# A change to a kernel

A Trainium2 kernel in raw Bass. Each change is traced through the code before it is run; then its result is given, and at the end why.

## The inputs

The reference program's inputs, by name, type and shape:

~~~text
x: float32 [8, 128, 128]
ctx_1024: float32 [8, 120, 128]
L0_attn_Wqkv: float32 [384, 128]
L0_attn_Wg: float32 [16, 128]
L0_attn_bg: float32 [16]
L0_attn_Wb: float32 [16, 128]
L0_attn_bb: float32 [16]
L0_attn_Wout: float32 [128, 128]
L0_xattn_Wq: float32 [128, 128]
L0_xattn_bq: float32 [128]
L0_xattn_Wk: float32 [128, 128]
L0_xattn_bk: float32 [128]
L0_xattn_Wv: float32 [128, 128]
L0_xattn_bv: float32 [128]
L0_xattn_Wo: float32 [128, 128]
L0_xattn_bo: float32 [128]
L0_ffn_W1: float32 [128, 512]
L0_ffn_b1: float32 [512]
L0_ffn_quantum_phases: float32 [512]
L0_ffn_quantum_weights_real: float32 [512]
L0_ffn_quantum_weights_imag: float32 [512]
L0_ffn_W2: float32 [512, 128]
L0_ffn_b2: float32 [128]
L1_attn_W_in: float32 [128, 512]
L1_attn_b_in: float32 [512]
L1_attn_W_x: float32 [256, 32]
L1_attn_b_x: float32 [32]
L1_attn_W_dt: float32 [256, 256]
L1_attn_b_dt: float32 [256]
L1_attn_W_out: float32 [256, 128]
L1_attn_b_out: float32 [128]
L1_attn_A_log: float32 [256, 16]
L1_attn_D_param: float32 [256]
L1_xattn_gamma_media: float32 [128]
L1_xattn_beta_media: float32 [128]
L1_xattn_gamma_lat: float32 [128]
L1_xattn_beta_lat: float32 [128]
L1_xattn_Wq: float32 [128, 1024]
L1_xattn_bq: float32 [1024]
L1_xattn_Wkv: float32 [128, 2048]
L1_xattn_bkv: float32 [2048]
L1_xattn_Wo: float32 [1024, 128]
L1_xattn_bo: float32 [128]
L1_ffn_W_r: float32 [128, 128]
L1_ffn_W_k: float32 [128, 128]
L1_ffn_W_v: float32 [128, 128]
L1_ffn_mu_r: float32 [128]
L1_ffn_mu_k: float32 [128]
~~~

## The kernel

This version passes the check below. Parts that the changes do not touch are left out, as marked.

~~~python
from contextlib import ExitStack
import numpy as np
import concourse.bass as bass
from concourse import mybir
F32 = mybir.dt.float32
BF16 = mybir.dt.bfloat16
ALU = mybir.AluOpType
ACT = mybir.ActivationFunctionType
AX = mybir.AxisListType
P = 128
B, T, D = 8, 128, 128
BT = B * T
HB = B // 2
# ... lines 14 to 17 left out
TC = 120
NM = TC // 16
NK = NM * 16
FF = 512
NF = FF // P
DI = 256
NH = DI // P
# ... lines 25 to 29 left out
PI_F = float(np.nextafter(np.float32(np.pi), np.float32(0)))
ROUND = 1.5 * 2.0 ** 23
# ... lines 32 to 57 left out
def columns(pack):
    at, out = 0, {}
# ... lines 60 to 63 left out
def decoder(nc, first, x, early, context, fold, late, rows, out):
    with ExitStack() as ctx:
        sems = {}
        def S(name):
            name = RIDES[name][0] if name in RIDES else name
            if name not in sems:
                sems[name] = ctx.enter_context(nc.semaphore(name))
            return sems[name]
# ... lines 72 to 81 left out
        def W(name):
            pack, at, w = where[name]
            return tiles[pack][:, at:at + w]
        row_in = sb("rows_in", [P, len(ROWS), D])
        pick = sb("pick_wide", [3 * 2 * NS, NS, P], BF16)
        ident = W("ident")
        xrow = sb("xrow", [P, 2, B, D])
        xres = sb("xres", [P, B, D])
        xcol = sb("xcol", [P, B, T])
# ... lines 91 to 114 left out
        ps = ctx.enter_context(nc.psum_tensor("ps", [P, 8 * BANK], F32))
        PARTS = [(0, HB), (HB, B - 1), (B - 1, B)]
        ORDER = [(1, 0), (1, 1), (2, 0), (2, 1), (3, 0), (3, 1), (4, 0), (4, 1), (5, 0), (6, 0), (5, 1), (5, 2), (6, 1), (6, 2)]
        def normed(n, k=B):
            if n in (4, 7):
                return 3 * B + k + (HB if n == 7 else 0) + (HB if k > HB else 0)
            if n == 5 and k > HB or n == 6 and k <= HB:
                return 5 * B + HB + k
            return {1: 0, 2: B, 3: 2 * B, 5: 5 * B, 6: 6 * B}[n] + k
# ... lines 124 to 132 left out
        def bank(k, n=1):
            return ps[:, k * BANK:(k + n) * BANK]
# ... lines 135 to 138 left out
        A = Arena()
# ... lines 140 to 142 left out
        A.at = 0
        sub_t = A(NC * 2 * DH * C)
        solved = A.at
        A.at = 0
        u_terms = A(2 * C * DH * (DH + 1)).rearrange("p (n i t j) -> p n i t j", n=2, t=C, i=DH)
        s_terms = A(2 * DH * DH * (C + 1)).rearrange("p (n i j t) -> p n i j t", n=2, i=DH, j=DH)
        A.at = max(A.at, solved)
# ... lines 150 to 153 left out
        A.at = end
# ... lines 155 to 169 left out
        NR = NC // 2
# ... lines 171 to 185 left out
        A = Arena()
# ... lines 187 to 193 left out
        A = Arena()
# ... lines 195 to 197 left out
        dtu = A(NH * BT).rearrange("p (n t) -> p n t", n=NH)
# ... lines 199 to 213 left out
        s3_ang = arena[:, hist_at:hist_at + NF * BT].rearrange("p (n t) -> p n t", n=NF)
        s3_t = c_wide.rearrange("p n t -> p (n t)").rearrange("p (n t) -> p n t", n=2)
# ... lines 216 to 279 left out
        def _(sp):
# ... lines 281 to 297 left out
            for b, end in PARTS:
                sp.wait_ge(S("normed"), normed(6, end))
                sp.dma_start(out[b:end].rearrange("b t c -> t b c"), xrow[:, 0, b:end]).then_inc(S("stored"), 16)
            sp.wait_ge(S("stored"), len(PARTS) * 16)
        @block.vector
        def _(ve):
# ... lines 304 to 309 left out
            def then(ins):
                step(ins)
                join()
            tt, stt, ts = nc.vector.tensor_tensor, nc.vector.scalar_tensor_tensor, nc.vector.tensor_scalar
            def landed(n, g, k):
                ve.wait_ge(S("projected"), (n - 1) * B + (g + 1) * HB)
                statistics(half(g), landing(g, k))
                ts(veps[:, g * HB:(g + 1) * HB], mv[:, g * HB:(g + 1) * HB, 1], EPS, None, ALU.add).then_inc(S("var"), 1)
# ... lines 318 to 334 left out
            def norm_finish(n, part, batches, src, dst):
                ve.wait_ge(S("rstd"), halves(n, part))
                for b in batches:
                    ts(dst[:, b], src[b], mv[:, b, 0:1], rstd[:, b:b + 1],
                       ALU.subtract, ALU.mult).then_inc(S("normed"), 1)
                ve.wait_ge(S("normed"), normed(n, batches[-1] + 1))
# ... lines 341 to 353 left out
            ts(cveps[0:TC], cmv[0:TC, :, 1], EPS, None, ALU.add).then_inc(S("ctx_var"), 1)
            for n in range(2):
# ... lines 356 to 358 left out
                nc.vector.tensor_reduce(norm2[n], square[:, n * T * DH:(n + 1) * T * DH].rearrange("p (t j) -> p t j", j=DH),
                                        AX.X, ALU.add).then_inc(S("square_sum"), 1)
                ve.wait_ge(S("square_sum"), n + 1)
                ts(norm2[n], norm2[n], 1e-24, None, ALU.max).then_inc(S("floored"), 1)
            for n, dst in ((0, K), (1, Q)):
                h = slice(n * T, (n + 1) * T)
                if n:
                    ve.wait_ge(*after("ctx_root", 1))
                    then(nc.vector.reciprocal(crstd[0:TC], crstd[0:TC]))
                    stt(cmean_rstd[0:TC], cmv[0:TC, :, 0], -1.0, crstd[0:TC], ALU.mult, ALU.mult).then_inc(S("ctx_rstd"), 1)
# ... lines 369 to 383 left out
            at, rows_k = 0, []
            for t in range(1, C):
                n = NC * t * DH
                rows_k.append(gram_k[:, at:at + n].rearrange("p (c i j) -> p c i j", i=t, j=DH))
                at += n
# ... lines 389 to 391 left out
            for t in range(1, C):
                step(nc.vector.tensor_reduce(low[:, :, t, 0:t], rows_k[t - 1], AX.X, ALU.add))
# ... lines 394 to 413 left out
            rows_i = [slice(0, DH // 2), slice(DH // 2, DH)]
            HI = DH // 2
            for c in range(NC):
# ... lines 417 to 421 left out
                if c:
# ... lines 423 to 428 left out
                    for g, h in enumerate(rows_i):
                        half_join(g)
                        nc.vector.tensor_reduce(U[:, c, h], ut[:, h], AX.X, ALU.add).then_inc(S("u_ready"), 1)
                if c + 1 < NC:
# ... lines 433 to 438 left out
                    for g, h in enumerate(rows_i):
                        half_join(g)
                        nc.vector.tensor_reduce(state[:, c + 1, h], st[:, h], AX.X, ALU.add).then_inc(S("state_ready"), 1)
# ... lines 442 to 448 left out
            step(nc.vector.tensor_reduce(parts[:, 0], prod_s[:, :, c % NR].rearrange("p j t i -> p t i j"), AX.X, ALU.add))
            join()
            then(nc.vector.tensor_reduce(parts[:, 1], prod_a[:, :, c % NR].rearrange("p j t i -> p t i j"), AX.X, ALU.add))
            tt(osb.rearrange("p (i t) -> p t i", i=DH)[:, c * C:], parts[:, 0], parts[:, 1], ALU.add).then_inc(S("osb_last"), 1)
            def key_rows(n):
                ve.wait_ge(S("key0_mm"), n + 1)
                stt(key0[:, n * HB:(n + 1) * HB],
                    bank(n)[:, 0:HB * TC].rearrange("p (b t) -> p b t", b=HB)[:, :, 0:NK], W("bk0"),
                    W("mask_k").unsqueeze(1).to_broadcast([P, HB, NK]), ALU.add, ALU.mult).then_inc(S("key0"), 1)
# ... lines 458 to 463 left out
            def normal(n, g, k):
                norm_finish(n, g, half(g), landing(g, k), xrow[:, n % 2])
# ... lines 466 to 482 left out
            def shifted(g):
                h = slice(g * HB, (g + 1) * HB)
# ... lines 485 to 487 left out
                tt(s2e[:, h], sc.rearrange("p b (m h) -> p b m h", h=H), by_head(s2m, g),
                   ALU.subtract).then_inc(S("score0_shift"), 1)
            def probabilities(g):
                h = slice(g * HB, (g + 1) * HB)
                ve.wait_ge(S("exp0"), g + 1)
                then(nc.vector.tensor_reduce(s2d[:, h], s2e[:, h].rearrange("p b m h -> p b h m"), AX.X, ALU.add))
# ... lines 494 to 502 left out
            normal(2, 1, 3)
            def fraction(k):
                ve.wait_ge(S("angle"), 2 * (k + 1))
                if k >= 2:
                    ve.wait_ge(S("fraction"), k - 1)
                whole, turns = s3_t[:, k % 2], s3_ang[:, k]
                then(ts(whole, turns, ROUND, None, ALU.add))
                stt(turns, whole, ROUND, turns, ALU.subtract, ALU.subtract).then_inc(S("fraction"), 1)
            def gate3(k):
                ve.wait_ge(S("sine"), k + 1)
                for m in range(2):
                    f = 2 * (k % 2) + m
                    ang = s3_ang[:, k, m * 512:(m + 1) * 512]
                    stt(ang, ang, s3_cf[:, f:f + 1], bank(s3_banks[k] + m), ALU.mult, ALU.add).then_inc(S("gated"), 1)
            def rectified(k):
                for m in range(2):
# ... lines 519 to 531 stand in the diff
            ve.wait_ge(S("gated"), 2 * NF)
            rectified(2)
            rectified(3)
            def b_left(g):
                ve.wait_ge(S("xdbl"), g + 1)
                ve.wait_ge(S("bc_high"), g + 1)
                return tt(bc_r[32:64, cols(g)], bc_f[0:32, cols(g)], bc_parts[0:32, cols(g)], ALU.subtract)
            def b_low(g):
                tt(bc_parts[64:96, cols(g)], bc_r[32:64, cols(g)], bc_parts[32:64, cols(g)],
                   ALU.subtract).then_inc(S("bc_parts"), 1)
            h0 = cols(0)
            ve.wait_ge(S("dt_exp"), 1)
            then(ts(dtu[:, 0, h0], bank(4), 1.0, None, ALU.add))
            stt(dtu[:, 0, h0], dtu[:, 0, h0], 1.0, bank(4), ALU.subtract, ALU.subtract).then_inc(S("dt_lost"), 1)
            b_left(0).then_inc(S("bc_left"), 1)
            ve.wait_ge(S("bc_left"), 1)
            then(nc.vector.tensor_copy(bc_parts[32:64, h0], bc_r[32:64, h0]))
# ... lines 549 to 555 stand in the diff
            then(tt(dtu[:, 0, h0], dt[:, 0, h0], u4[:, 0, h0], ALU.mult))
            def drive_of(q):
                g, n, s = at_step(q)
                ve.wait_ge(S("b_mm"), q + 1)
                if s == 0 and q:
                    ve.wait_ge(S("dtu_ready"), q // NS)
                tt(chain(q), dtu[:, n, cols(g)], chain(q), ALU.mult).then_inc(S("drive"), 1)
            def scan_of(q):
                ve.wait_ge(S("fade"), q + 1)
                ve.wait_ge(S("drive"), q + 1)
                if q >= NBUF:
                    ve.wait_ge(S("read_out"), q - NBUF + 1)
                nc.vector.tensor_tensor_scan(hist[:, q % NBUF], fade[:, q % NFADE], chain(q), 0.0,
                                             ALU.mult, ALU.add).then_inc(S("scan"), 1)
            def gate_turned(m):
                ve.wait_ge(*after("y_back", m + 1))
                ve.wait_ge(S("gz"), m + 1)
                at = cols(m // 2)
                tt(yg[:, m % 2, at], y_back(m), gz[:, m % 2, at], ALU.mult).then_inc(S("y_gated"), 1)
            def variances(g):
                h = slice(g * HB, (g + 1) * HB)
                statistics(range(g * HB, (g + 1) * HB), sbuf_rows(0))
                ts(veps[:, h], mv[:, h, 1], EPS, None, ALU.add).then_inc(S("var"), 1)
            def normal4(g):
                norm_finish(4, g, range(g * HB, (g + 1) * HB), sbuf_rows(0), xrow[:, 0])
            def latents(g):
                ve.wait_ge(S("lat_rstd"), g + 1)
                for b in range(g * HB, (g + 1) * HB):
                    ts(kv_lat[:, b], xrow[:, 0, b], lat_rstd[:, b:b + 1], None, ALU.mult).then_inc(S("normed"), 1)
# ... lines 585 to 639 left out
            def add5(b):
# ... lines 641 to 643 left out
                tt(xrow[:, 1, b], out5_bank(b), xres[:, b], ALU.add).then_inc(S("y5_out"), 1)
            def stat5(b):
                ve.wait_ge(S("y5_out"), b + 1)
                then(nc.vector.bn_stats(stats[:, b], xrow[:, 1, b]))
                then(nc.vector.bn_aggr(mv[:, b], stats[:, b]))
                for first, last in PARTS:
                    if b == last - 1:
                        ts(veps[:, first:last], mv[:, first:last, 1], EPS, None, ALU.add).then_inc(S("var"), 1)
            def finish5(part):
                norm_finish(5, part, range(*PARTS[part]), sbuf_rows(1), xrow[:, 1])
            def gated_residual(part):
                first, last = PARTS[part]
                h = slice(first * T, last * T)
                ve.wait_ge(S("recept"), part + 1)
                ve.wait_ge(S("kv_mm"), last)
                then(stt(gate6[:, h], gate6[:, h], 1.0, bank(key6[part])[:, 0:(last - first) * T], ALU.add, ALU.mult))
                then(stt(xrow[:, 0, first:last], gate6[:, h].rearrange("p (b c) -> p b c", c=D), 0.5,
                         xrow[:, 1, first:last], ALU.mult, ALU.add))
            def variances6(part):
                first, last = PARTS[part]
                statistics(range(first, last), sbuf_rows(0))
                ts(veps[:, first:last], mv[:, first:last, 1], EPS, None, ALU.add).then_inc(S("var"), 1)
            def finish6(part):
                norm_finish(6, part, range(*PARTS[part]), sbuf_rows(0), xrow[:, 0])
# ... lines 668 to 704 left out
        def _(po):
# ... lines 706 to 711 left out
            def then(ins):
                step(ins)
                join()
            tt, ts = nc.gpsimd.tensor_tensor, nc.gpsimd.tensor_scalar
# ... lines 716 to 735 left out
            ts(bgcum, bgcum, -1.0, None, ALU.mult).then_inc(S("decayed"), 1)
# ... lines 737 to 744 left out
            at = 0
# ... lines 746 to 786 left out
            def residual(n, g, bias):
                h = slice(g * HB, (g + 1) * HB)
                po.wait_ge(S("normed"), normed(n - 1))
                tt(xres[:, h], xrow[:, (n - 1) % 2, h], bias.unsqueeze(1).to_broadcast([P, HB, D]),
                   ALU.add).then_inc(S("residual"), 1)
            def residual_half(n, g, bias):
                h = slice(g * HB, (g + 1) * HB)
                po.wait_ge(S("normed"), normed(n - 1, HB * (g + 1)))
                tt(xres[:, h], xrow[:, (n - 1) % 2, h], bias.unsqueeze(1).to_broadcast([P, HB, D]),
                   ALU.add).then_inc(S("residual"), 1)
# ... lines 797 to 806 left out
            ts(s3_th, s3_th, PI_F, -PI_F, ALU.min, ALU.max).then_inc(S("theta"), 1)
# ... lines 808 to 810 left out
            ts(s3_bias, s3_bias, 1 / TWO_PI, None, ALU.mult).then_inc(S("theta"), 1)
# ... lines 812 to 822 left out
            ts(s3_cf, s3_cf, 0.1, None, ALU.mult).then_inc(S("gate_factor"), 1)
# ... lines 824 to 830 left out
            for n in range(NH):
                ts(diag_d[:, n], ident, W("d_skip")[:, n:n + 1], None, ALU.mult).then_inc(S("diag_d"), 1)
# ... lines 833 to 839 left out
            def softplus(m, part):
# ... lines 841 to 853 left out
                if part == 4:
                    join()
                    po.wait_ge(S("dt_log"), m + 1)
                    tt(dt_of(m), dt_of(m), dt_l[:, m - 1], ALU.add).then_inc(S("dt"), 1)
# ... lines 858 to 868 left out
            def scaled_latents(g, part):
                h = slice(g * HB, (g + 1) * HB)
                if part == 0:
                    po.wait_ge(S("turned"), 3 * B + HB * (g + 1))
                    step(tt(kv_lat[:, h], kv_lat[:, h], row_in[:, ROWS.index("g_lat")].unsqueeze(1).to_broadcast([P, HB, D]), ALU.mult))
                else:
                    join()
                    tt(kv_lat[:, h], kv_lat[:, h], row_in[:, ROWS.index("be_lat")].unsqueeze(1).to_broadcast([P, HB, D]),
                       ALU.add).then_inc(S("kv_lat"), 1)
            for q in range(NQ - 1):
# ... lines 879 to 888 left out
                if q == NK4 + 9:
                    po.wait_ge(S("fold_bo_sum"), 1)
                    tt(fold_bo[:], fold_bo[:], row_in[:, ROWS.index("bo1")], ALU.add).then_inc(S("fold_bo"), 1)
# ... lines 892 to 911 left out
            ts(omm[:, 0:1], W("mu_k"), -1.0, 1.0, ALU.mult, ALU.add).then_inc(S("one_minus_mu"), 1)
            ts(omm[:, 1:2], W("mu_r"), -1.0, 1.0, ALU.mult, ALU.add).then_inc(S("one_minus_mu"), 1)
            po.wait_ge(S("one_minus_mu"), 2)
            for n, (w, mu) in enumerate((("w_k", "mu_k"), ("w_r", "mu_r"))):
                ts(w_now[:, n], W(w), W(mu), None, ALU.mult).then_inc(S("w_mixed"), 1)
                ts(w_prev[:, n], W(w), omm[:, n:n + 1], None, ALU.mult).then_inc(S("w_mixed"), 1)
# ... lines 918 to 924 left out
        def _(ac):
            act = nc.scalar.activation
            tables = [0]
            def table_of(function):
                if tables[0]:
                    ac.wait_ge(S("table"), tables[0])
                act(table[:], ident[:, 0:1], function, bias=float(function == ACT.Ln)).then_inc(S("table"), 1)
                tables[0] += 1
            def columns_out(n, g):
                ac.wait_ge(S("turned"), (n - 1) * B + HB * (g + 1))
                act(xcol[:, g * HB:(g + 1) * HB], turned_bank(n, g).rearrange("p (b t) -> p b t", b=HB),
                    ACT.Copy).then_inc(S("xcol"), 1)
            for b in range(0, B, 2):
                ac.wait_ge(S("qkv_mm"), b + 1)
                act(qkvt[:, :, b], bank(b)[:, 0:3 * D + 2 * H].rearrange("p (n h) -> p n h", h=H), ACT.Copy).then_inc(S("qkv_even"), 1)
# ... lines 940 to 953 left out
            act(k_ps, K, ACT.Copy).then_inc(S("k_ps"), 1)
            ac.wait_ge(S("w_start"), 1)
            ac.wait_ge(S("beta_v"), 1)
            act(w_ps[:, own], X[:, own, :, DH:], ACT.Copy).then_inc(S("w_ps"), 1)
            for g in range(2):
                ac.wait_ge(S("fold_qk_mm"), 4 * (g + 1))
                act(fold_qk[:, 4 * g:4 * g + 4], bank(6 + g).rearrange("p (h c) -> p h c", h=4), ACT.Copy).then_inc(S("fold_qk"), 1)
            ac.wait_ge(S("ctx_rstd"), 1)
            for b in range(B):
                act(kv_ctx[0:TC, b], kv_ctx[0:TC, b], ACT.Identity, bias=cmean_rstd[0:TC, b:b + 1],
                    scale=crstd[0:TC, b:b + 1]).then_inc(S("ctx_norm"), 1)
            ac.wait_ge(S("late_in"), 16)
            act(pick[:], W("pick")[0:96, 0:NS].unsqueeze(2).to_broadcast([96, NS, P]), ACT.Copy).then_inc(S("pick"), 1)
            ac.wait_ge(S("low_ready"), 1)
            ac.wait_ge(S("k_end"), 1)
            act(kend_ps, Kend.rearrange("p c t j -> p c j t"), ACT.Copy).then_inc(S("kend_ps"), 1)
            ac.wait_ge(S("cleared"), 4)
            at = 0
            for t in range(C):
                k, n = (6, at) if t < C - 1 else (7, 0)
                if t == C - 1:
                    ac.wait_ge(S("solved"), 1)
                    act(U[:, 0], v_ps[:, 0].rearrange("p t i -> p i t"), ACT.Copy).then_inc(S("u_first"), 1)
                    act(X[:, 1:NC - NP, :, 0:DH], v_ps[:, 1:NC - NP], ACT.Copy).then_inc(S("u_first"), 1)
                ac.wait_ge(S("att_mm"), 1 if t < C - 1 else 2)
                act(att[:, :, t, 0:t + 1], bank(k)[:, n:n + NC * (t + 1)].rearrange("p (c i) -> p c i", i=t + 1),
                    ACT.Copy).then_inc(S("att_raw"), 1)
                at += NC * (t + 1)
            def outputs_out(g):
                n = (NR - g) * C
                ac.wait_ge(S("o_mm"), NR * (g + 1) - g)
                act(osb.rearrange("p (i t) -> p i t", i=DH)[:, :, g * NR * C:g * NR * C + n],
                    bank(6 + g)[:, 0:n * DH].rearrange("p (t i) -> p i t", i=DH), ACT.Copy).then_inc(S("osb"), 1)
            for c in range(NC - 1):
# ... lines 988 to 991 left out
                if c == NC - NP - 1:
                    ac.wait_ge(S("solved_last"), 1)
                    act(w_ps[:, lent], X[:, lent, :, DH:], ACT.Copy).then_inc(S("w_ps"), 1)
                if c:
                    if c >= 3:
                        ac.wait_ge(S("u_ready"), 2 * (c - 2))
                    act(u_terms[:, c % 2, :, :, DH], X[:, c, :, 0:DH].rearrange("p t i -> p i t"), ACT.Copy).then_inc(S("u0_laid"), 1)
# ... lines 999 to 1001 left out
                act(s_terms[:, c % 2, :, :, C], state[:, c], ACT.Copy, scale=gcum[:, c, C - 1:C]).then_inc(S("s_laid"), 1)
            ac.wait_ge(S("u_ready"), 2 * (NC - 3))
            act(u_terms[:, (NC - 1) % 2, :, :, DH], X[:, NC - 1, :, 0:DH].rearrange("p t i -> p i t"), ACT.Copy).then_inc(S("u0_laid"), 1)
# ... lines 1005 to 1007 left out
            act(ot[:, 512:].rearrange("p (n i) -> p n i", i=DH),
                bank(6, 2).rearrange("p (i n) -> p n i", i=DH)[:, P // 2:], ACT.Copy).then_inc(S("o_rows_second"), 1)
            ac.wait_ge(S("o_cols_mm"), 2 * HB)
            act(otT[:, 512:], bank(5), ACT.Copy).then_inc(S("o_cols_second"), 1)
# ... lines 1012 to 1014 left out
            def exponentials0(g):
                e = s2_e[:, g * HB * NK:(g + 1) * HB * NK]
                ac.wait_ge(S("score0_shift"), g + 1)
                act(e, e, ACT.Exp, scale=float(DH) ** -0.5).then_inc(S("exp0"), 1)
            def turned0(g):
                ac.wait_ge(S("probT0_mm"), HB * (g + 1))
                act(s2_pT[0:NK, g * 512:(g + 1) * 512], bank(4 + g)[0:NK], ACT.Copy).then_inc(S("probT0"), 1)
# ... lines 1022 to 1024 left out
            columns_out(1, 0)
            queries0(0)
            columns_out(1, 1)
# ... lines 1028 to 1034 left out
            act(na, na, ACT.Copy, scale=-1.0).then_inc(S("neg_a"), 1)
# ... lines 1036 to 1038 left out
            act(s3_sin, s3_th, ACT.Sin).then_inc(S("theta_sin"), 1)
            turned0(1)
            mixed0(1)
            def angle(k, blocks=(0, 1)):
                for m in blocks:
                    f = 2 * (k % 2) + m
                    ac.wait_ge(S("hid_mm"), 2 * k + m + 1)
                    act(s3_ang[:, k, m * 512:(m + 1) * 512], bank(s3_banks[k] + m), ACT.Identity,
                        bias=s3_bias[:, f:f + 1], scale=0.1 / TWO_PI).then_inc(S("angle"), 1)
            def rectified(k):
                for m in range(2):
                    f = 2 * (k % 2) + m
                    ac.wait_ge(S("gated"), 2 * k + m + 1)
                    act(s3_act[0][:, f], s3_ang[:, k, m * 512:(m + 1) * 512], ACT.Relu,
                        bias=W("b1")[:, f:f + 1]).then_inc(S("act3"), 1)
            def sine(k):
                ac.wait_ge(S("fraction"), k + 1)
                act(s3_ang[:, k], s3_ang[:, k], ACT.Sin, scale=-2 * PI_F).then_inc(S("sine"), 1)
            columns_out(2, 0)
            angle(0)
            angle(1)
            columns_out(2, 1)
            sine(0)
            angle(2, (0,))
            sine(1)
            angle(2, (1,))
            rectified(0)
# ... lines 1066 to 1073 stand in the diff
            def gate_in(n, g, k):
                ac.wait_ge(S("z_mm"), NH * g + n + 1)
                act(gz[:, n, cols(g)], bank(k), ACT.Silu, bias=W("b_in")[:, NH + n:NH + n + 1]).then_inc(S("gz"), 1)
            def rows_b(g, k):
                ac.wait_ge(S("xdbl_mm"), g + 1)
                act(bc_f[0:32, cols(g)], bank(k)[0:32], ACT.Identity, bias=W("b_x")[0:32]).then_inc(S("xdbl"), 1)
                act(bc_parts[0:32, cols(g)], bank(k)[0:32], ACT.Identity, bias=W("b_x")[0:32]).then_inc(S("bc_high"), 1)
            def step_abs(m, k, dst):
                ac.wait_ge(S("dt_mm"), m + 1)
                act(dst, bank(k), ACT.Abs, bias=W("b_dt")[:, m % 2:m % 2 + 1]).then_inc(S("dt_abs"), 1)
            def step_relu(m, k, dst):
                ac.wait_ge(S("dt_mm"), m + 1)
                act(dst, bank(k), ACT.Relu, bias=W("b_dt")[:, m % 2:m % 2 + 1]).then_inc(S("dt_relu"), 1)
            def step_exp(m, dst):
                ac.wait_ge(S("dt_abs"), m + 1)
                act(dst, dst, ACT.Exp, scale=-1.0).then_inc(S("dt_exp"), 1)
            def step_log(m, dst, src):
                ac.wait_ge(S("dt_exp"), m + 1)
                act(dst, src, ACT.Ln, bias=1.0).then_inc(S("dt_log"), 1)
            def block_of(tile, m):
                return tile[:, m % 2, cols(m // 2)]
            def fading(q):
                g, n, s = at_step(q)
                if s == 0:
                    ac.wait_ge(S("dt"), q // NS + 1)
                if q >= NFADE:
                    ac.wait_ge(S("scan"), q - NFADE + 1)
                act(fade[:, q % NFADE].rearrange("p (b t) -> p b t", t=T)[:, :, 1:],
                    dt[:, n, cols(g)].rearrange("p (b t) -> p b t", t=T)[:, :, 1:], ACT.Exp,
                    scale=neg_a[:, n, s:s + 1]).then_inc(S("fade"), 1)
# ... lines 1104 to 1113 stand in the diff
            table_of(ACT.Exp)
            ac.wait_ge(S("fade_zero"), 1)
            ac.wait_ge(S("neg_a"), 2)
            fading(0)
            fading(1)
            fading(2)
            def latents_out(g):
                ac.wait_ge(S("turned"), 3 * B + HB * (g + 1))
                act(kvT[:, g * HB:(g + 1) * HB, TC:], bank(6 + g).rearrange("p (b t) -> p b t", b=HB), ACT.Identity,
                    bias=W("be_lat"), scale=W("g_lat")).then_inc(S("kvT_lat"), 1)
            def query_out(g, h):
                ac.wait_ge(S("q5_mm"), g * XH + h + 1)
                act(s5_q[g][h], query_bank(g, h), ACT.Identity,
                    bias=fold_bq[:, h:h + 1], scale=float(D) ** -0.5).then_inc(S("q5"), 1)
            def exponentials(u):
                ac.wait_ge(S("sim_max"), u + 1)
# ... lines 1130 to 1134 left out
            def turned_out(u):
# ... lines 1136 to 1138 left out
                act(s5_pT[:, u % 2], turned5_bank(u), ACT.Copy).then_inc(S("probT5"), 1)
            def mixed_out(u):
# ... lines 1141 to 1143 left out
                act(s5_z[:, u % 4], mixed5_bank(u), ACT.Copy).then_inc(S("z5"), 1)
            def y_out(m):
                ac.wait_ge(S("seen_used"), (m + 1) * NS)
                act(yg[:, m % 2, cols(m // 2)], y_bank(m), ACT.Copy).then_inc(S("y0_out"), 1)
            def scaled5(u):
                ac.wait_ge(*after("inverse5", u + 1))
                for h in range(2):
                    ins = act(s5_p[:, u % 2, h], s5_p[:, u % 2, h], ACT.Copy, scale=s5_rden[:, u % 2, h:h + 1])
# ... lines 1152 to 1155 left out
            for q in range(NQ):
                if q == 0:
                    step_abs(1, 6, block_of(dt_e, 1))
                    step_relu(1, 6, block_of(dt, 1))
                if q == 1:
                    step_exp(1, block_of(dt_e, 1))
                if q == 3:
                    for k in range(2):
                        ac.wait_ge(S("fold_vo_mm"), 4 * (k + 1))
                        act(fold_vo[:, 4 * k:4 * k + 4], bank(4 + k).rearrange("p (h c) -> p h c", h=4), ACT.Copy).then_inc(S("fold_vo"), 1)
                if q == 5:
                    columns_out(3, 1)
# ... lines 1168 to 1172 left out
                if q == 15:
                    step_abs(2, 6, block_of(dt_e, 2))
                    step_relu(2, 6, block_of(dt, 2))
# ... lines 1176 to 1179 left out
                if q == 19:
                    ac.wait_ge(S("bc_left"), 2)
                    act(bc_parts[32:64, cols(1)], bc_r[32:64, cols(1)], ACT.Copy).then_inc(S("bc_mid"), 1)
                if q == 20:
                    step_abs(3, 4, block_of(dt_e, 3))
                    step_relu(3, 4, block_of(dt, 3))
# ... lines 1186 to 1197 left out
                if q in (29, 30):
                    k = q - 29
                    ac.wait_ge(S("ctxT5_mm"), HB * (k + 1))
                    act(kvT[:, k * HB:(k + 1) * HB, 0:TC], bank(CTX_BANKS[k]).rearrange("p (b t) -> p b t", b=HB)[:, :, 0:TC],
                        ACT.Identity, bias=W("be_med"), scale=W("g_med")).then_inc(S("kvT_ctx"), 1)
                if q in (32, 33):
                    k = q - 32
                    ac.wait_ge(*after("ctx_back", HB * (k + 1)))
                    act(kv_ctx[0:TC, k * HB:(k + 1) * HB], bank(CTX_BANKS[k])[0:TC].rearrange("p (b c) -> p b c", b=HB),
                        ACT.Copy).then_inc(S("kv_ctx"), 1)
                if q == NK4 + 3:
                    ac.wait_ge(S("fold_bo_mm"), 1)
                    act(fold_bq[:], bank(7)[:, 0:XH], ACT.Copy, scale=float(D) ** -0.5).then_inc(S("fold_bq"), 1)
                    act(fold_bo[:], bank(7)[:, D:2 * D], ACT.Copy).then_inc(S("fold_bo_sum"), 1)
                if q == NK4 + 7:
                    ac.wait_ge(*after("mean_rstd", 1))
                    for b in range(HB):
                        act(xrow[:, 0, b], bank(4)[:, b * D:(b + 1) * D], ACT.Identity, bias=mean_rstd[:, b:b + 1],
                            scale=rstd[:, b:b + 1]).then_inc(S("normed"), 1)
                if q == NK4 + 9:
                    ac.wait_ge(S("lat_rstd"), 1)
                    ac.wait_ge(S("normed"), normed(4, HB))
                    for b in range(HB):
                        act(kv_lat[:, b], xrow[:, 0, b], ACT.Copy, scale=lat_rstd[:, b:b + 1]).then_inc(S("normed"), 1)
# ... lines 1222 to 1252 left out
            def columns6_out(part):
                first, last = PARTS[part]
                ac.wait_ge(S("turned"), 4 * B + last)
                act(xpad[:, first:last, 1:], bank(turned6[part])[:, 0:(last - first) * T].rearrange("p (b t) -> p b t", t=T),
                    ACT.Copy).then_inc(S("xpad"), 1)
# ... lines 1258 to 1264 left out
            def tanh6(part):
                first, last = PARTS[part]
                ac.wait_ge(S("r6_mm"), last)
                act(gate6[:, first * T:last * T], bank(turned6[part])[:, 0:(last - first) * T], ACT.Tanh,
                    scale=0.5).then_inc(S("recept"), 1)
# ... lines 1270 to 1295 left out
        def _(pe):
            mm, turn = nc.tensor.matmul, nc.tensor.transpose
            xT = W("xT").rearrange("p (b t) -> p b t", b=B)
            def stay_awake(n, k):
                for _ in range(n):
                    mm(bank(k)[:, 0:256], ident, W("w_qkvgb")[:, 0:256], start=True, stop=True)
            def turn_half(n, g):
                for b in range(g * HB, (g + 1) * HB):
                    pe.wait_ge(S("normed"), normed(n, b + 1))
                    turn(turned_bank(n, g)[:, b % HB * T:(b % HB + 1) * T], xrow[:, n % 2, b], ident).then_inc(S("turned"), 1)
            pe.wait_ge(S("first_in"), 16)
            for b in range(B):
                if b == HB:
                    pe.wait_ge(S("second_in"), 16)
                mm(bank(b)[:, 0:3 * D + 2 * H], xT[:, b], W("w_qkvgb"), start=True, stop=True).then_inc(S("qkv_mm"), 1)
            pe.wait_ge(S("qkv_even"), B // 2)
            pe.wait_ge(S("qkv_odd"), B // 2)
            for m in range(2):
                ins = turn(bank(4)[:, m * T:(m + 1) * T], qkvt[:, 3 * DH + m].rearrange("p b h -> p (b h)"), ident)
            ins.then_inc(S("gates_turned"), 1)
            for n, (k, sem) in ((0, (1, "kq_turned")), (1, (0, "kq_turned")), (3, (2, "v_turned"))):
                for j in range(DH):
                    ins = turn(bank(2 * n, 2)[:, j * T:(j + 1) * T],
                               qkvt[:, k * DH + j].rearrange("p b h -> p (b h)"), ident)
# ... lines 1320 to 1324 left out
            for h in range(XH):
                mm(bank(6, 2)[:, h * D:(h + 1) * D], fq[:, h], fk[:, h], start=True, stop=True).then_inc(S("fold_qk_mm"), 1)
# ... lines 1327 to 1330 left out
            for k, (at, end) in enumerate(((0, cells), (cells, cells + NC * C))):
                pe.wait_ge(S("gram_q"), C - 1 + k)
                for j in range(DH):
                    ins = mm(bank(6 + k)[:, 0:end - at], ident, gram_j[:, at:end, j], start=(j == 0), stop=(j == DH - 1))
                ins.then_inc(S("att_mm"), 1)
            pe.wait_ge(S("att_raw"), C)
            for c in range(0, NC - 1, 2):
                n_c = min(2, NC - 1 - c)
                at = c % NR * C * DH
                for n, pr in enumerate((prod_s, prod_a)):
                    pe.wait_ge(S("prods"), 2 * (c + n_c - 1) + n + 1)
                    for j in range(C):
                        ins = mm(bank(6 + c // NR)[:, at:at + n_c * C * DH], ident,
# ... lines 1344 to 1350 left out
            for g in range(2):
                mm(bank(g)[:, 0:HB * TC], W("wk0"), W("ctxT")[:, g * HB * TC:(g + 1) * HB * TC],
                   start=True, stop=True).then_inc(S("key0_mm"), 1)
            def residual_in(n, g, k):
# ... lines 1355 to 1358 left out
                mm(bank(k), ident, xres[:, g * HB:(g + 1) * HB], start=True, stop=False)
# ... lines 1360 to 1363 left out
            for i in range(DH):
                turn(bank(6, 2)[:, i * P:(i + 1) * P], osb[:, i * T:(i + 1) * T], ident).then_inc(S("o_rows_mm"), 1)
            def turn_outputs(g):
                for b in range(g * HB, (g + 1) * HB):
                    turn(bank(4, 2)[:, b * T:(b + 1) * T], ot[:, b * D:(b + 1) * D], ident).then_inc(S("o_cols_mm"), 1)
            def project1(g):
                for b in range(g * HB, (g + 1) * HB):
                    mm(bank(2, 2)[:, b * D:(b + 1) * D], otT[:, b * T:(b + 1) * T], W("w_out0"),
# ... lines 1372 to 1380 left out
            for g in range(2):
                for b in range(g * HB, (g + 1) * HB):
                    ins = mm(bank(6, 2)[0:NK, b * D:(b + 1) * D], cT[:, b, 0:NK], W("wv0"), start=True, stop=True)
                ins.then_inc(S("val0_mm"), 1)
            def query0(g):
                pe.wait_ge(S("xcol"), g + 1)
                mm(bank(g), W("wq0"), xcol[:, g * HB:(g + 1) * HB], start=True, stop=True).then_inc(S("q0_mm"), 1)
            def scores0(g):
                pe.wait_ge(S("q0"), g + 1)
                pe.wait_ge(S("val0"), g + 1)
                for b in range(g * HB, (g + 1) * HB):
                    mm(bank(2, 2)[:, b * T:b * T + NK], s2_q[:, b * T:(b + 1) * T], key0[:, b],
                       start=True, stop=True).then_inc(S("score0"), 1)
            def turn_probabilities0(g):
                pe.wait_ge(S("prob0"), g + 1)
                for b in range(g * HB, (g + 1) * HB):
                    turn(bank(4, 2)[0:NK, b * T:(b + 1) * T], s2_p[:, b * NK:(b + 1) * NK], ident).then_inc(S("probT0_mm"), 1)
            def mix0(g):
                pe.wait_ge(S("probT0"), g + 1)
                for b in range(g * HB, (g + 1) * HB):
                    mm(bank(0, 2)[:, b * T:(b + 1) * T], val0[0:NK, b], s2_pT[0:NK, b * T:(b + 1) * T],
                       start=True, stop=True).then_inc(S("o0_mm"), 1)
            def project2(g):
                pe.wait_ge(S("o0"), g + 1)
                for b in range(g * HB, (g + 1) * HB):
                    mm(bank(2, 2)[:, b * D:(b + 1) * D], s2_oT[:, b * T:(b + 1) * T], W("wo0"),
                       start=False, stop=b % HB == HB - 1).then_inc(S("projected"), 1)
            turn_half(1, 0)
# ... lines 1409 to 1411 left out
            turn_half(1, 1)
# ... lines 1413 to 1417 left out
            stay_awake(1, 6)
            mix0(0)
            stay_awake(1, 6)
# ... lines 1421 to 1424 left out
            stay_awake(1, 6)
            project2(1)
            w2 = W("w2").rearrange("p (f c) -> p f c", f=NF)
            def hidden(k, blocks=(0, 1)):
                g = k // 2
                pe.wait_ge(S("xcol"), 2 + g + 1)
                for m in blocks:
                    f = 2 * (k % 2) + m
                    mm(bank(s3_banks[k] + m), W("w1")[:, f * P:(f + 1) * P], xcol[:, g * HB:(g + 1) * HB],
                       start=True, stop=True).then_inc(S("hid_mm"), 1)
            def project3(g, k):
                for first in (0, 2):
                    pe.wait_ge(*((S("act3"), first + 2) if g == 0 else after("act3_second", first + 2)))
                    for b in range(g * HB, (g + 1) * HB):
                        for f in (first, first + 1):
                            ins = mm(bank(k)[:, b % HB * D:(b % HB + 1) * D], s3_act[g][:, f, b % HB * T:(b % HB + 1) * T], w2[:, f],
                                     start=False, stop=(f == NF - 1 and b == (g + 1) * HB - 1))
                        if first:
                            ins.then_inc(S("projected"), 1)
            turn_half(2, 0)
            hidden(0)
            hidden(1)
            turn_half(2, 1)
            hidden(2)
            hidden(3)
            pe.wait_ge(S("gated"), 1)
            residual_in(3, 0, 0)
            project3(0, 0)
            stay_awake(8, 1)
# ... lines 1454 to 1474 stand in the diff
            residual_in(3, 1, 7)
            project3(1, 7)
            def widen_b(q):
                g, n, s = at_step(q)
                if q == 2:
                    pe.wait_ge(S("dt"), 1)
                if q >= 3:
                    pe.wait_ge(S("scan"), q - 2)
                if q == NK4:
                    pe.wait_ge(S("bc_parts"), 2)
                mm(chain(q), pick[:, s], bc_parts[0:96, cols(g)], start=True, stop=True).then_inc(S("b_mm"), 1)
            def skip_term(n, g):
                for b in range(HB):
                    mm(y_bank(n)[:, b * T:(b + 1) * T], u4[:, n, (g * HB + b) * T:(g * HB + b + 1) * T], diag_d[:, n],
                       start=(b == 0), stop=False)
            def accumulate(p):
# ... lines 1491 to 1495 left out
                for b in range(HB):
                    ins = mm(y_bank(p // NS)[:, b * T:(b + 1) * T], seen[:, p % NBUF, b * T:(b + 1) * T], ident,
                             is_transpose=True, start=False, stop=last and b == HB - 1)
                ins.then_inc(S("seen_used"), 1)
            def turn_back(m):
                pe.wait_ge(S("y0_out"), m + 1)
                for b in range(HB):
                    at = (m // 2 * HB + b) * T
                    ins = turn(y_back(m)[:, b * T:(b + 1) * T], yg[:, m % 2, at:at + T], ident)
                ins.then_inc(S("y_back"), 1)
            wo = W("w_out").rearrange("p (n c) -> p n c", n=NH)
            fold_v, fold_o = fv, fo
            def output4(g, k, batches, landed=False):
                pe.wait_ge(S("y_gated"), NH * (g + 1))
                for b in batches:
                    for n in range(NH):
                        ins = mm(bank(k)[:, b * D:(b + 1) * D], yg[:, n, (g * HB + b) * T:(g * HB + b + 1) * T], wo[:, n],
                                 start=(n == 0 and not landed),
                                 stop=(n == NH - 1 and (not landed or b == batches[-1])))
                    ins.then_inc(S("projected"), 1)
            def turn_latents(g):
                for b in range(g * HB, (g + 1) * HB):
                    pe.wait_ge(S("normed"), normed(7, b + 1))
                    turn(bank(6, 2)[:, b * T:(b + 1) * T], kv_lat[:, b], ident).then_inc(S("turned"), 1)
            def query(g, h):
# ... lines 1521 to 1525 left out
                mm(query_bank(g, h), fold_qk[:, h], kvT[:, g * HB:(g + 1) * HB, TC:], start=True, stop=True).then_inc(S("q5_mm"), 1)
            def similar(u):
# ... lines 1528 to 1533 left out
                for i in range(2):
                    ins = mm(sim_bank(u)[:, i * 256:i * 256 + KV], s5_q[b // HB][h + i][:, b % HB * T:(b % HB + 1) * T], kvT[:, b],
                             start=True, stop=True)
                ins.then_inc(S("sim"), 1)
            def turn_probabilities(u):
# ... lines 1539 to 1545 left out
                for h in range(2):
                    turn(turned5_bank(u)[0:TC, h * T:(h + 1) * T], s5_p[:, u % 2, h, 0:TC], ident)
                    ins = turn(turned5_bank(u)[:, (2 + h) * T:(3 + h) * T], s5_p[:, u % 2, h, TC:], ident)
                ins.then_inc(S("probT5_mm"), 1)
            def mix_context(u):
# ... lines 1551 to 1557 left out
                mm(mixed5_bank(u), kv_ctx[0:TC, b], s5_pT[0:TC, u % 2, 0:2 * T], start=True, stop=False)
                mm(mixed5_bank(u), kv_lat[:, b], s5_pT[:, u % 2, 2 * T:], start=False, stop=True).then_inc(S("z5_mm"), 1)
            def output5(u):
# ... lines 1561 to 1567 left out
                for i in range(2):
                    ins = mm(out5_bank(b), s5_z[:, u % 4, i * T:(i + 1) * T], fold_vo[:, h + i],
                             start=(h + i == 0), stop=(h + i == XH - 1))
                ins.then_inc(S("y5_part"), 1)
            def turn6(part):
                first, last = PARTS[part]
                for b in range(first, last):
                    pe.wait_ge(S("normed"), normed(5, b + 1))
                    turn(bank(turned6[part])[:, (b - first) * T:(b - first + 1) * T], xrow[:, 1, b], ident).then_inc(S("turned"), 1)
            def mix6(part):
# ... lines 1578 to 1581 left out
                mm(k6, w_now[:, 0], xpad[:, first:last, 1:], start=True, stop=False)
                mm(k6, w_prev[:, 0], xpad[:, first:last, 0:T], start=False, stop=True).then_inc(S("k6_mm"), 1)
                for b in range(first, last):
                    r6 = bank(turned6[part])[:, (b - first) * D:(b - first + 1) * D]
                    mm(r6, xpad[:, b, 1:], w_now[:, 1], start=True, stop=False)
                    mm(r6, xpad[:, b, 0:T], w_prev[:, 1], start=False, stop=True).then_inc(S("r6_mm"), 1)
            def out6(part):
                first, last = PARTS[part]
                pe.wait_ge(S("k_act"), part + 1)
                for b in range(first, last):
                    mm(bank(key6[part])[:, (b - first) * D:(b - first + 1) * D], kact[:, b * T:(b + 1) * T], W("w_v"),
                       start=True, stop=True).then_inc(S("kv_mm"), 1)
            pe.wait_ge(S("bc_parts"), 1)
            pe.wait_ge(S("pick"), 1)
            pe.wait_ge(S("xdbl"), 1)
            widen_b(0)
            widen_b(1)
            for n in range(NH):
                ins = steps(1, 6, n)
            ins.then_inc(S("dt_mm"), 1)
            stay_awake(4, 0)
            pe.wait_ge(S("diag_d"), NH)
            for q in range(NQ):
                if q + 2 < NQ:
                    widen_b(q + 2)
                if q >= 2:
                    p = q - 2
                    if p % NS == 0:
                        skip_term(p // NS % NH, p // NK4)
                    accumulate(p)
                if q in (1, 2):
                    for h in range(4 * (q - 1), 4 * q):
                        mm(bank(4, 2)[:, h * D:(h + 1) * D], fold_v[:, h], fold_o[:, h], start=True, stop=True).then_inc(S("fold_vo_mm"), 1)
                if q == 4:
                    pe.wait_ge(S("dt_relu"), 2)
                    turn_half(3, 1)
                if q == 6:
                    pe.wait_ge(S("xcol"), 6)
                    pe.wait_ge(S("fold_vo"), 2)
                if q in (6, 7):
                    project4(q - 6, 1, q - 2, "u_mm")
                if q == 12:
                    pe.wait_ge(S("u_in"), 2 * NH)
                    pe.wait_ge(S("dt_relu"), 2)
                if q in (12, 13):
                    ins = steps(2, 6, q - 12)
                    if q == 13:
                        ins.then_inc(S("dt_mm"), 1)
                if q in (14, 15):
                    ins = narrow(1, 7, q - 14)
                    if q == 15:
                        ins.then_inc(S("xdbl_mm"), 1)
                if q in (17, 18):
                    ins = steps(3, 4, q - 17)
                    if q == 18:
                        ins.then_inc(S("dt_mm"), 1)
                if q == 20:
                    pe.wait_ge(S("dt_relu"), 3)
                    project4(NH, 0, 6, "z_mm")
                if q == 21:
                    pe.wait_ge(S("bc_high"), 2)
                    project4(NH + 1, 0, 7, "z_mm")
                if q == 22:
                    pe.wait_ge(S("y0_out"), 1)
                    project4(NH, 1, 0, "z_mm")
                if q == 23:
                    pe.wait_ge(S("dt_relu"), 4)
                    project4(NH + 1, 1, 4, "z_mm")
# ... lines 1650 to 1652 left out
                if q in (28, 29):
                    k = q - 28
                    for i in range(HB):
                        turn(bank(CTX_BANKS[k])[:, i * T:i * T + TC], kv_ctx[0:TC, k * HB + i],
                             ident[0:TC, 0:TC]).then_inc(S("ctxT5_mm"), 1)
                if q in (31, 32):
                    k = q - 31
                    pe.wait_ge(S("kvT_ctx"), k + 1)
                    for i in range(HB):
                        turn(bank(CTX_BANKS[k])[0:TC, i * D:(i + 1) * D], kvT[:, k * HB + i, 0:TC],
                             ident).then_inc(S("ctx_back"), 1)
                if NK4 - 1 <= q < NK4 + 3:
                    for h in range(2 * (q - NK4 + 1), 2 * (q - NK4 + 2)):
                        mm(bank(7)[:, h:h + 1], fk[:, h], W("bq1")[:, h:h + 1], start=(h == 0), stop=False)
                        last = mm(bank(7)[:, D:2 * D], W("bv1")[:, h:h + 1].to_broadcast([P, P]), fo[:, h],
# ... lines 1668 to 1678 left out
                if NK4 + 5 <= q < NK4 + 10:
                    stay_awake(2, 6)
# ... lines 1681 to 1692 left out
                if q == NK4 + 22:
                    pe.wait_ge(S("y_gated"), NH + 1)
# ... lines 1695 to 1749 left out
def layout(i):
# ... lines 1751 to 1763 left out
    v = {
# ... lines 1765 to 1767 left out
        "ident": np.eye(P, dtype=np.float32),
# ... lines 1769 to 1779 left out
        "w_in": i["L1_attn_W_in"], "b_in": col(i["L1_attn_b_in"]), "w_x": blocks(i["L1_attn_W_x"]),
# ... lines 1781 to 1809 left out
~~~

## The check

Each version is built for the chip and then run in the instruction-level simulator with its race detector on. The run must end, and the outputs must be finite and agree with the reference within bounds. A version can fail by a data race, a semaphore race, a deadlock, NaN or inf, wrong values, a read of memory that it has not written, or a refusal by the build. The simulator fills memory that was never written with NaN and refuses most reads of bytes that still belong to an earlier tile.

## Change 1, to the kernel above

~~~diff
--- before.py
+++ after.py
@@ -519,13 +519,21 @@
                     f = 2 * (k % 2) + m
                     ts(s3_act[1][:, f], s3_ang[:, k, m * 512:(m + 1) * 512], W("b1")[:, f:f + 1], 0.0,
                        ALU.add, ALU.max).then_inc(S("act3_second"), 1)
+            def last_fraction(m):
+                ve.wait_ge(S("angle"), 7 + m)
+                ve.wait_ge(S("fraction"), 2 + m)
+                at = slice(m * 512, (m + 1) * 512)
+                whole, turns = s3_t[:, 1, at], s3_ang[:, 3, at]
+                then(ts(whole, turns, ROUND, None, ALU.add))
+                stt(turns, whole, ROUND, turns, ALU.subtract, ALU.subtract).then_inc(S("fraction"), 1)
             fraction(0)
             fraction(1)
             gate3(0)
             gate3(1)
             fraction(2)
+            last_fraction(0)
             landed(3, 0, 0)
-            fraction(3)
+            last_fraction(1)
             normal(3, 0, 0)
             gate3(2)
             gate3(3)
@@ -549,7 +557,7 @@
             b_low(0)
             ve.wait_ge(S("dt_lost"), 1)
             ve.wait_ge(S("dt_relu"), 1)
-            then(tt(dt[:, 0, h0], bank(3), dtu[:, 0, h0], ALU.subtract))
+            then(tt(dt[:, 0, h0], bank(0), dtu[:, 0, h0], ALU.subtract))
             ve.wait_ge(S("dt_log"), 1)
             tt(dt[:, 0, h0], bank(5), dt[:, 0, h0], ALU.add).then_inc(S("dt"), 1)
             ve.wait_ge(S("dt"), 1)
@@ -1066,8 +1074,14 @@
             rectified(1)
             angle(3)
             sine(2)
-            sine(3)
-            columns_out(3, 0)
+            for m in range(2):
+                ac.wait_ge(S("fraction"), 4 + m)
+                ins = act(s3_ang[:, 3, m * 512:(m + 1) * 512], s3_ang[:, 3, m * 512:(m + 1) * 512], ACT.Sin, scale=-2 * PI_F)
+            ins.then_inc(S("sine"), 1)
+            for m in range(2):
+                ac.wait_ge(S("turned"), 2 * B + 2 * (m + 1))
+                act(xcol[:, 2 * m:2 * m + 2], bank(4 - 3 * m)[:, 0:2 * T].rearrange("p (b t) -> p b t", b=2),
+                    ACT.Copy).then_inc(S("xcol"), 1)
             def inner(n, g, k):
                 ac.wait_ge(S("u_mm"), NH * g + n + 1)
                 act(u4[:, n, cols(g)], bank(k), ACT.Silu, bias=W("b_in")[:, n:n + 1]).then_inc(S("u_in"), 1)
@@ -1104,10 +1118,10 @@
             for n in range(NH):
                 inner(n, 0, 4 + n)
             table_of(ACT.Exp)
-            step_abs(0, 3, bank(4))
+            step_abs(0, 0, bank(4))
             step_exp(0, bank(4))
             rows_b(0, 2)
-            step_relu(0, 3, bank(3))
+            step_relu(0, 0, bank(0))
             table_of(ACT.Ln)
             ac.wait_ge(S("dt_lost"), 1)
             step_log(0, bank(5), bank(4))
@@ -1454,21 +1468,28 @@
             def project4(n, g, k, sem):
                 mm(bank(k), W("w_in")[:, n * P:(n + 1) * P], xcol[:, g * HB:(g + 1) * HB],
                    start=True, stop=True).then_inc(S(sem), 1)
-            turn_half(3, 0)
-            pe.wait_ge(S("xcol"), 5)
-            for n in range(NH):
-                project4(n, 0, 4 + n, "u_mm")
+            for b in range(HB):
+                pe.wait_ge(S("normed"), normed(3, b + 1))
+                turn(bank(4 - b // 2 * 3)[:, b % 2 * T:(b % 2 + 1) * T], xrow[:, 1, b], ident).then_inc(S("turned"), 1)
+            for m in range(2):
+                pe.wait_ge(S("xcol"), 5 + m)
+                for n in range(NH):
+                    ins = mm(bank(4 + n)[:, 2 * m * T:2 * (m + 1) * T], W("w_in")[:, n * P:(n + 1) * P], xcol[:, 2 * m:2 * m + 2],
+                             start=True, stop=True)
+                    if m:
+                        ins.then_inc(S("u_mm"), 1)
             wx = W("w_x").rearrange("p (n s) -> p n s", n=NH)
             wdt = W("w_dt").rearrange("p (n d) -> p n d", n=NH)
             def narrow(g, k, n):
                 return mm(bank(k)[0:32], wx[:, n], u4[:, n, cols(g)], start=(n == 0), stop=(n == NH - 1))
             def steps(m, k, n):
                 return mm(bank(k), wdt[:, n, m % 2 * P:(m % 2 + 1) * P], u4[:, n, cols(m // 2)], start=(n == 0), stop=(n == NH - 1))
-            pe.wait_ge(S("gated"), 2 * NF)
+            pe.wait_ge(S("gated"), 6)
             for n in range(NH):
                 pe.wait_ge(S("u_in"), n + 1)
-                ins = steps(0, 3, n)
+                ins = steps(0, 0, n)
             ins.then_inc(S("dt_mm"), 1)
+            pe.wait_ge(S("gated"), 2 * NF)
             for n in range(NH):
                 ins = narrow(0, 2, n)
             ins.then_inc(S("xdbl_mm"), 1)
~~~

### Trace

1. The diff, hunk by hunk.
   - VectorE: `last_fraction(m)` replaces `fraction(3)` with two 512-column halves. It touches `s3_t[:, 1]`, `s3_ang[:, 3]`, `angle` and `fraction`.
   - VectorE: the first step-size subtraction reads `bank(0)` instead of `bank(3)`.
   - ScalarE: `sine(3)` becomes two Sin halves with one `sine` increment. `columns_out(3, 0)` becomes two copies, from banks 4 and 1, each incrementing `xcol`.
   - ScalarE: `step_abs(0, ...)` and `step_relu(0, ...)` use bank 0 instead of bank 3.
   - TensorE: the four transposes go to banks 4 and 1, and `project4` for g=0 is split in two halves of batches. `steps(0, 0, n)` writes bank 0 after `gated` 6, and `narrow` waits for `gated` 8.

2. Fraction counts. `fraction(0)`, `(1)`, `(2)` leave `fraction` at 3. `last_fraction(0)` waits `angle` 7 and `fraction` 2 and gives 4. `last_fraction(1)` waits `angle` 8 and `fraction` 3 and gives 5. ScalarE waits 3 in `sine(2)`, then 4 and 5 for the halves. Does slot 1 of `s3_t` still hold data for `fraction(1)`? Its last reader is the `stt` that raised `fraction` to 2, and `last_fraction(0)` waits for 2. The second half uses other columns. `sine` still ends at 4, and its last increment sits on the second Sin, whose `gate3(3)` reader needs both halves. Closed, given ScalarE's strict FIFO.

3. Transposes. `pe.wait_ge(S("normed"), normed(3, b + 1))` runs for b=0..3. b=0,1 go to bank 4 at columns 0 and 128, and b=2,3 go to bank 1. `turned` goes 17, 18, 19, 20. ScalarE waits 2B+2 = 18 and reads `bank(4)`, then 20 and reads `bank(1)`, each 256 columns into `xcol[:, 0:2]` and `xcol[:, 2:4]`. Shapes agree. While ScalarE reads bank 4 for m=0, TensorE writes bank 1. No bank is shared there.

4. Is bank 1 free of `gate3(0)` by then? `project3(0, 0)` waits `act3` 2 and then 4. `rectified(1)` on ScalarE waits `gated` 3 and 4, so `gated` is at least 4 and both blocks of k=0 and k=1 are read. `stay_awake(8, 1)` on bank 1 comes earlier on the same queue. The values in `s3_banks` are left out, so the banks of k=2 and k=3 are not asserted here.

5. Split projection. m=0 waits `xcol` 5, which the copy out of bank 4 raised, then writes columns 0:256 of banks 4 and 5. m=1 waits 6 and writes columns 256:512. Does the second `start=True` harm the first half? The Trainium skill's PSUM page says `first_mm` clears bits over the bank and not data, and neither half accumulates further. `u_mm` reaches 1 after bank 4's second half and 2 after bank 5's. `inner(0, 0, 4)` reads bank 4 while TensorE is at bank 5. This part closes.

6. Bank 0 as the new home of step sizes: earlier users. `residual_in(3, 0, 0)` and `project3(0, 0)` left the landing there. VectorE reads it in `landed(3, 0, 0)` and in `normal(3, 0, 0)`, whose per-batch `ts` reads raise `normed`. The transpose of b=3 waits `normed(3, 4)`, so all those reads precede `steps(0, 0, n)`. The entry into bank 0 is ordered.

7. Bank 0: later users. Which TensorE instructions write bank 0 after `dt_mm` 1? The printed sequence is:
   `pe.wait_ge(S("gated"), 2 * NF)`, `narrow(0, 2, n)` into bank 2, `residual_in(3, 1, 7)` and `project3(1, 7)` into bank 7, then `pe.wait_ge(S("bc_parts"), 1)`, `pick` 1, `xdbl` 1, `widen_b(0)`, `widen_b(1)`, `steps(1, 6, n)`, then `stay_awake(4, 0)`.
   `stay_awake(4, 0)` runs four matmuls `mm(bank(0)[:, 0:256], ident, ..., start=True)`. They overwrite 256 columns of bank 0 with rows of `w_qkvgb`. With the step sizes in bank 3 this did not touch them, but now it does.

8. Does some wait put those four matmuls after the last read of bank 0? The last read on VectorE is `then(tt(dt[:, 0, h0], bank(0), dtu[:, 0, h0], ALU.subtract))`. In VectorE's order it stands after `b_low(0)`, which raises `bc_parts` to 1, and after waits on `dt_lost` and `dt_relu`. So `bc_parts` 1 is reached before that read. `widen_b(0)` and `widen_b(1)` have no wait: `q == 2`, `q >= 3` and `q == NK4` are all false. `steps` has no wait. `xdbl` comes from `rows_b(0, 2)`, ahead of `step_relu` on ScalarE. The wait that would cover the read, `dt` 1 in `widen_b(2)`, comes after `stay_awake(4, 0)`, inside the q loop.

9. The ScalarE side of the same bank. `step_relu(0, 0, bank(0))` both reads and writes bank 0, after `rows_b`. TensorE needs only `bc_parts` 1, which depends on `xdbl`, `bc_high`, `bc_left` and `bc_mid`-like steps on VectorE, and none of the printed ones depends on `dt_relu`. Thus ScalarE's write, VectorE's read and TensorE's four writes of one bank have no order among them as far as TensorE is concerned. The PSUM page warns that two engines on one bank and quadrant at once raise a collision. The finding here is an unordered pair of accesses on every schedule.

10. `xcol` counts downstream. Stages 1 and 2 leave 4, the new halves make it 5 and 6, and `columns_out(3, 1)` at ScalarE's q=5 makes it 7, where formerly it made 6. TensorE at q=6 still has `pe.wait_ge(S("xcol"), 6)` before `project4(q - 6, 1, q - 2, "u_mm")`, which reads `xcol[:, 4:8]`. Six is now met by the g=0 halves.

11. Does another wait at q=6 cover that read? `fold_vo` 2 is raised at ScalarE's q=3, before `columns_out(3, 1)` in its queue. `widen_b(8)` waits `scan` 6, which needs `fade` 6. Three fades are issued before the loop; where the rest sit is in left-out lines. Those of `accumulate` are left out too. No printed line orders the copy ahead of the projection, so a second unordered pair is left: ScalarE writing `xcol[:, 4:8]` and TensorE reading it, possibly with stage-2 columns.

12. Operand rules. The moved VectorE subtraction has one PSUM input and one SBUF input, as the skill requires. ScalarE reading and writing bank 0 in fp32 is allowed. Nothing here points to a build refusal. No new wait exceeds its reachable count: `xcol` 6, `gated` 6 and 8, `turned` 20 and `fraction` 5 are all reached, so a deadlock is not expected.

13. Weighing. The bank 0 fault is met first: `stay_awake(4, 0)` comes before the q loop and is unordered with ScalarE's `step_relu` and VectorE's subtraction on every schedule. The stale `xcol` 6 follows at q=6. Wrong values could result from either, but the race detector is expected to report the unordered accesses first. The forecast is a data race.

Verdict before the run: it fails with a data race (chance of passing: 2 in 100).

### Result

The version failed with a data race.

~~~text
PsumBankConflict: PSUM bank conflict (core 0): PE WRITE(ps) and the earlier Activation WRITE(ps) both use PSUM bank 0, partitions 0-31, and nothing orders them: the earlier instruction is Activation instruction #114 and engine PE is only synchronized with Activation instructions through #113.
Prior Instruction I-2389 : ACT Activation wait:S[dt_mm]>=1 out=[dt.float32@ps_set:[[4096, 128], [1, 512]]] in=[dt.float32@ps_set:[[4096, 128], [1, 512]], dt.float32@late_in_set+2132:[[2847, 128], [1, 1]], 1, 0] func=ActivationFunctionType.Relu  update:S[dt_relu]++1
Current Instruction I-3429 :  PE Matmult out=[dt.float32@ps_set:[[4096, 128], [1, 256]]] in=[dt.float32@first_in_set:[[1570, 128], [1, 256]], dt.float32@first_in_set+1442:[[1570, 128], [1, 128]]] start_tensor_calc=True stop_tensor_calc=True tile_size=(128, 128) tile_position=(0, 0) 
~~~

## Trying a fix

Steps 7 to 9 found this: the PE write of 256 columns is `stay_awake(4, 0)`, and the Activation #114 write is `step_relu(0, 0, bank(0))`, which raises `dt_relu`. Bank 3, vacated by the change, can take the filler. Step 10's `xcol` 6 must become 7.

~~~diff
--- before.py
+++ after.py
@@ -1621,5 +1621,5 @@
                 ins = steps(1, 6, n)
             ins.then_inc(S("dt_mm"), 1)
-            stay_awake(4, 0)
+            stay_awake(4, 3)
             pe.wait_ge(S("diag_d"), NH)
             for q in range(NQ):
@@ -1638,5 +1638,5 @@
                     turn_half(3, 1)
                 if q == 6:
-                    pe.wait_ge(S("xcol"), 6)
+                    pe.wait_ge(S("xcol"), 7)
                     pe.wait_ge(S("fold_vo"), 2)
                 if q in (6, 7):
~~~

TensorE has waited for `gated` 8, and the step sizes formerly occupied bank 3 past the same point, so the filler there should meet nobody. The next printed writes that could reach bank 0 follow `dt` 1 in `widen_b(2)`. Count 7 restores the order after `columns_out(3, 1)` and is reachable. The risk is in left-out lines: `RIDES` may count on the old totals of `xcol` or `fraction`, and `s3_banks` is unseen. Chance of passing: 84 in 100.

The patched version passed the check.

The run confirms that the message is gone and the check passes; the patched version was not run on a chip. `stay_awake(4, 3)` cures the overlap and keeps both the split halves and the step sizes in bank 0. It gives up no printed overlap and adds no wait. The wait for `xcol` 7 restores the old order, but no run tested it alone, so its need rests on the code.

## Why change 1 failed

The rule is that accesses by different engines to one PSUM bank and quadrant need an order between them, whatever the written values are for. It comes from the message and the Trainium skill's PSUM page, which says that two engines in one bank and quadrant at once raise `PSUM_COLLISION` and can lose data.

On a chip, a filler landing before VectorE's read would also replace step sizes. Before the change the step sizes stood in another bank than the filler, so the missing order did no harm.

The trace in hindsight. The forecast of a data race was right. Steps 7 to 9 decided it. The message names ScalarE's write against TensorE's; the VectorE read of step 8 is a further unordered access by the code, which the message does not name.

The second fault, steps 10 and 11, is not settled by the runs: the first stopped before it could show, and the patched version mends both places at once. Step 11 rests partly on left-out fades and `accumulate` waits, and step 4 leaves `s3_banks` open; both steps say so.

To carry over. When a PSUM operand moves to another bank, list every later write to that bank, filler matmuls included, and every access to its quadrants by another engine. Then find what orders each one against the operand's accesses. When one increment is split in two, recount the later waits on that semaphore.
